# A change to a kernel

A Trainium2 kernel in raw Bass. Each change is traced through the code before it is run; then its result is given, and at the end why.

## The inputs

From the reference program:

~~~python
kernel_name = 'mk_perceiver_d2_seqx_r4_64f019'
~~~

The reference program's inputs, by name, type and shape:

~~~text
x: float32 [16, 64, 256]
ctx_1024: float32 [16, 256, 256]
mask_BxS2_ik0: int32 [16, 256]
L0_xattn_ln_l_w: float32 [256]
L0_xattn_ln_l_b: float32 [256]
L0_xattn_ln_c_w: float32 [256]
L0_xattn_ln_c_b: float32 [256]
L0_xattn_Wq: float32 [256, 1024]
L0_xattn_Wkv: float32 [256, 2048]
L0_xattn_Wo: float32 [1024, 256]
L0_xattn_bo: float32 [256]
L0_attn_wq: float32 [256, 64]
L0_attn_bq: float32 [64]
L0_attn_wqc: float32 [64, 128]
L0_attn_bqc: float32 [128]
L0_attn_wqr: float32 [256, 128]
L0_attn_bqr: float32 [128]
L0_attn_wkv: float32 [256, 64]
L0_attn_bkv: float32 [64]
L0_attn_wkr: float32 [256, 128]
L0_attn_bkr: float32 [128]
L0_attn_wkc: float32 [64, 128]
L0_attn_bkc: float32 [128]
L0_attn_wv: float32 [64, 256]
L0_attn_bv: float32 [256]
L0_attn_wo: float32 [256, 256]
L0_attn_bo: float32 [256]
L0_ffn_ln1_g: float32 [256]
L0_ffn_ln1_b: float32 [256]
L0_ffn_ln2_g: float32 [256]
L0_ffn_ln2_b: float32 [256]
L0_ffn_Wq: float32 [256, 256]
L0_ffn_Wk: float32 [256, 256]
L0_ffn_Wv: float32 [256, 256]
L0_ffn_Wo: float32 [256, 256]
L0_ffn_Wg: float32 [256, 8]
L0_ffn_W1: float32 [8, 256, 1024]
L0_ffn_b1: float32 [8, 1024]
L0_ffn_W2: float32 [8, 1024, 256]
L0_ffn_b2: float32 [8, 256]
L1_xattn_Wq: float32 [256, 256]
L1_xattn_bq: float32 [256]
L1_xattn_Wk: float32 [256, 256]
L1_xattn_bk: float32 [256]
L1_xattn_Wv: float32 [256, 256]
L1_xattn_bv: float32 [256]
L1_xattn_Wo: float32 [256, 256]
L1_xattn_bo: float32 [256]
L1_attn_W_Q: float32 [256, 256]
L1_attn_W_K: float32 [256, 256]
L1_attn_W_V: float32 [256, 256]
L1_attn_W_O: float32 [256, 256]
L1_ffn_k0: bool [512, 1024]
L1_ffn_k1: bool [1024, 1024]
L1_ffn_k2: bool [1024, 256]
L1_ffn_s0: float32 []
L1_ffn_s1: float32 []
L1_ffn_s2: float32 []
~~~

## The kernel

This version passes the check below. Parts that the changes do not touch are left out, as marked.

~~~python
from contextlib import ExitStack
import numpy as np
import concourse.bass as bass
from concourse import mybir
F32 = mybir.dt.float32
F32R = mybir.dt.float32r
BF16 = mybir.dt.bfloat16
U8 = mybir.dt.uint8
U32 = mybir.dt.uint32
I32 = mybir.dt.int32
ALU = mybir.AluOpType
ACT = mybir.ActivationFunctionType
AX_X = mybir.AxisListType.X
P = 128
B, N, D, S = 16, 64, 256, 256
T = B * N // P
KD = D // P
H = 16
INNER = 1024
VW = 66
XVW = 18
E, F = 8, 1024
FT = F // P
BT = 256
# ... lines 25 to 36 left out
def build(nc, a, out):
    with ExitStack() as ctx:
# ... lines 39 to 45 left out
        def sem(name):
            return ctx.enter_context(nc.semaphore(name))
        ps = ctx.enter_context(nc.psum_tensor("ps", [P, 8, 512], F32))
# ... lines 49 to 112 left out
        slotf = sb("slotf", [P, T, 2])
# ... lines 114 to 117 left out
        before = sb("before", [P, P], BF16)
# ... lines 119 to 124 left out
        class X0:
            cin = sb("x0cin", [P, 2, 4, D])
            cn = sb("x0cn", [P, 4, D])
            lat = sb("x0lat", [P, D])
# ... lines 129 to 140 left out
            attT = sb("x0attT", [P, 8, P])
# ... lines 142 to 146 left out
            wo = sb("x0wo", [P, 8, D])
# ... lines 148 to 150 left out
        class SB:
            hT = sb("sa_hT", [P, KD, P])
            cqkvT = sb("cqkvT", [P, P])
            rope = sb("rope", [P, 4, P])
# ... lines 155 to 163 left out
            attT = sb("sa_attT", [P, KD, P])
# ... lines 165 to 175 left out
        yg = [nc.alloc_sbuf_tensor_at(f"yg{i}", [P, 2, D], F32, offset=yg_at + 8 * D * i) for i in range(4)]
        xg_at = at[0]
        xg = [sb(f"xg{i}", [P, 2, D]) for i in range(2)]
        xT_hi = [sb(f"moe_xT_hi{i}", [P, KD, BT], F32R) for i in range(2)]
        xT_lo = [sb(f"moe_xT_lo{i}", [P, KD, BT], F32R) for i in range(2)]
# ... lines 181 to 188 stand in the diff
        eh_hi = [sb(f"eh_hi{i}", [P, 512], F32R) for i in range(3)]
        eh_lo = [sb(f"eh_lo{i}", [P, 512], F32R) for i in range(2)] + eh_lo
        assert at[0] <= u_at
# ... lines 192 to 207 left out
        class X1:
# ... lines 209 to 220 left out
            attT = sb("x1attT", [P, KD, P])
# ... lines 222 to 287 left out
        def routed(span, n):
            return span == 0 and n < 2 * T and is_ffn(n)
# ... lines 290 to 297 left out
        for _n in range(-2, 2 * T + 2):
# ... lines 299 to 332 left out
        class Ring:
            def __init__(self, banks, fills, by_dve, fill, by_act_sem, by_dve_sem, more_by_dve=()):
# ... lines 335 to 343 left out
            def wait_emptied(self, eng, t, k):
                eng.wait_ge(*self.emptied[self.at[t, k]])
            def wait_filled(self, eng, t, k):
                eng.wait_ge(self.fill, self.at[t, k] + 1)
# ... lines 348 to 351 left out
        class SA:
            fill = sem("sa_fill")
            by_act = sem("sa_by_act")
            by_dve = sem("sa_by_dve")
# ... lines 356 to 360 left out
            rope = sem("sa_rope")
# ... lines 362 to 370 left out
        class C0:
            fill, by_act, by_dve = SA.fill, SA.by_act, SA.by_dve
# ... lines 373 to 378 left out
            scores = sem("c0_scores")
            exp = sem("c0_exp")
            clip = sem("c0_clip")
            pv = sem("c0_pv")
# ... lines 383 to 386 left out
        FILLS = [(("x0", 0), k) for k in ("cT0", "cT1", "K0", "K1", "lat", "K2", "K3", "q0", "q1", "A00", "A01", "A10", "A11", "v0", "v1", "A20", "A21", "A30", "A31")]
        for t in range(T):
            nxt = t + 1 < T
            FILLS += [(("x0", t), f"v{i}") for i in range(2, 4)]
            FILLS += [(("x0", t + 1), k) for k in ("cT0", "cT1", "lat") if nxt]
            FILLS += [(("x0", t), f"v{i}") for i in range(4, 8)]
            if nxt:
                FILLS += [(("x0", t + 1), k) for k in ("q0", "q1", "A00", "A01")] + [(("x0", t), "T0")]
# ... lines 395 to 401 stand in the diff
            X1_FILLS += [(("x1", t - 1), "T")] * (t > 0) + [(("x1", t + 1), "lat"), (("x1", t + 1), "k0")] + [(("x1", t - 1), "y")] * (t > 0)
            X1_FILLS += [(("x1", t), "neg1"), (("x1", t + 1), "k1"), (("x1", t + 1), "q"), (("x1", t + 1), "v0"), (("x1", t + 1), "v1")]
        _lo = 2 * T
        X1_FILLS += [(_lo, "hT"), (_lo, "k"), (("x1", T - 2), "pv"), (("x1", T - 1), "neg0"), (("x1", T - 2), "T"), (_lo, "q"), (_lo, "v"), (_lo + 1, "hT"),
                     (("x1", T - 2), "y"), (("x1", T - 1), "neg1"), (_lo + 1, "k"), (_lo + 1, "q"), (_lo + 1, "v"), (_lo + 2, "hT"), (_lo + 2, "k"),
                     (("x1", T - 1), "pv"), (("x1", T - 1), "T"), (_lo + 2, "q"), (("x1", T - 1), "y")]
# ... lines 408 to 414 stand in the diff
                    return [(m, k)] if routed(_lo, m) else []
                def _ff(kind, *which):
                    return [(("ff", t), kind) for t in which] if _lo else []
                FILLS += _at(_n, "neg")
                if _lo and _n >= _hi - 3:
                    if _n == _hi - 3:
                        FILLS += _at(_n + 2, "k", "q") + _at(_n - 1, "pv") + _ff("T", 0, 1) + _at(_n + 2, "v") + _at(_n - 1, "T", "y") + _ff("T", 2, 3)
                    else:
                        f = 3 * (_n - _hi + 2)
                        FILLS += _ff("h", f, f + 1) + _at(_n - 1, "pv") + _ff("h", *range(f + 2, min(f + 3, FT))) + _ff("T", 4, 5) * (_n == _hi) + _at(_n - 1, "T", "y")
                    continue
                FILLS += _at(_n + 2, *(("lat", "rope", "qkc") if is_mla(_n + 2) else ("k", "q") if not _lo or _n > _lo else ())) + _at(_n - 1, "pv")
                _early = mla_pair(_n + 2)
                FILLS += _routed(_n - 3, "router") + _at(_n + 2, "v") + _at(_n + 3, "hT") * _early + _at(_n - 1, "T", "y")
                FILLS += _at(_n + 3, "hT") * (not _early) + _routed(_n - 2, "mT") + _routed(_n - 3, "rank")
# ... lines 430 to 436 stand in the diff
        def bank_of(t, k):
            return RS.bank(("x0", t), k)
        def wait_emptied(eng, t, k):
            RS.wait_emptied(eng, ("x0", t), k)
        def wait_filled(eng, t, k):
            RS.wait_filled(eng, ("x0", t), k)
        def wait_bank(pe, t, k):
            RS.wait_free(pe, ("x0", t), k)
        S_BANK, PV_BANK = (4, 5), 6
        def pe_x0(pe):
            g = X0
            def fill_cT(t, i):
# ... lines 449 to 454 left out
                last.then_inc(C0.fill, 1)
            def fill_lat(t):
                pe.wait_ge(ln_done, 2 * t + 2)
                wait_bank(pe, t, "lat")
                dst = bank_of(t, "lat")
                for i in range(KD):
                    last = nc.tensor.transpose(dst[:, i * P:i * P + P], g.lat[:, i * P:i * P + P], ident)
                last.then_inc(C0.fill, 1)
            def fill_q(t, i):
                if i == 0:
                    if t == 0:
                        pe.wait_ge(ld["x0q"], 16)
                    wait_emptied(pe, t, "lat")
# ... lines 468 to 474 left out
                last.then_inc(C0.fill, 1)
            def fill_K(i):
# ... lines 477 to 484 left out
                last.then_inc(C0.fill, 1)
            def fill_A(t, gr):
                pg, kc = divmod(gr, KD)
                if gr == 0:
                    if t == 0:
                        wait_emptied(pe, 0, "K2")
                        wait_emptied(pe, 0, "K3")
                    wait_emptied(pe, t, "q0")
                if gr == 2:
                    wait_emptied(pe, t, "q1")
                for par in range(2):
                    wait_bank(pe, t, f"A{gr}{par}")
                for j in range(4):
                    for par in range(2):
# ... lines 499 to 501 left out
                        if j == 3:
                            last.then_inc(C0.fill, 1)
            def fill_v(t, i):
                tok, half = i // 2, i % 2
# ... lines 506 to 516 left out
                last.then_inc(C0.fill, 1)
            def scores(t, u):
# ... lines 519 to 530 left out
                last.then_inc(C0.scores, 1)
            def values(t, pg):
# ... lines 533 to 547 left out
                last.then_inc(C0.pv, 1)
            def fill_T(t, pg):
# ... lines 550 to 554 left out
                last.then_inc(C0.fill, 1)
            def fill_y(t):
                if t == 0:
                    pe.wait_ge(ld["x0o"], 16)
                wait_emptied(pe, t, "T0")
                wait_emptied(pe, t, "T1")
                wait_bank(pe, t, "y")
# ... lines 562 to 567 stand in the diff
            fill_K(1)
            fill_lat(0)
            fill_K(2)
# ... lines 571 to 579 left out
            for t in range(T):
# ... lines 581 to 594 left out
                if nxt:
# ... lines 596 to 599 left out
                    fill_T(t, 0)
                    fill_A(t + 1, 1)
                    fill_v(t + 1, 0)
                    fill_A(t + 1, 2)
                    fill_T(t, 1)
# ... lines 605 to 611 stand in the diff
                wait_filled(act, t, "cT0")
                nc.scalar.activation(g.cT[:, 0, :], bank_of(t, "cT0"), ACT.Identity, bias=vec("ln_c_b", 0), scale=vec("ln_c_w", 0)).then_inc(C0.by_act, 1)
            def lat(t):
                wait_filled(act, t, "lat")
                for i in range(KD):
                    last = nc.scalar.activation(g.latT[:, i, :], bank_of(t, "lat")[:, i * P:i * P + P], ACT.Identity,
                                                bias=vec("ln_l_b", i), scale=vec("ln_l_w", i))
                last.then_inc(C0.by_act, 1)
            def q(t):
                wait_filled(act, t, "q0")
                nc.scalar.activation(g.qT[:, 0:4, :], bank_of(t, "q0"), ACT.Copy).then_inc(C0.by_act, 1)
            def K(i):
                wait_filled(act, 0, f"K{i}")
                nc.scalar.activation(g.wkT[:, 2 * i:2 * i + 2, :], bank_of(0, f"K{i}"), ACT.Copy).then_inc(C0.by_act, 1)
            def A_upper(t, gr):
                pg, kc = divmod(gr, KD)
                for par in range(2):
                    wait_filled(act, t, f"A{gr}{par}")
                    nc.scalar.activation(g.A_hi[:, kc, :, pg, par, :, :].rearrange("p b j n -> p j b n"),
                                         bank_of(t, f"A{gr}{par}").rearrange("p (j b n) -> p j b n", j=4, b=2), ACT.Copy).then_inc(C0.A_hi, 1)
            def v(t, i):
                wait_filled(act, t, f"v{i}")
                nc.scalar.activation(g.v[:, i // 2, 0:8, 0:64], bank_of(t, f"v{i}").rearrange("p (h d) -> p h d", h=8), ACT.Copy).then_inc(C0.by_act, 1)
            def exp(t, u):
                act.wait_ge(C0.scores, 8 * t + u + 1)
                nc.scalar.activation(g.pT[:, u, :], ps[:, S_BANK[u % 2], :], ACT.Exp, scale=64.0 ** -0.5).then_inc(C0.exp, 1)
            def attT(t):
                wait_filled(act, t, "T0")
                nc.scalar.activation(g.attT[:, 0:4, :], bank_of(t, "T0"), ACT.Copy).then_inc(C0.by_act, 1)
# ... lines 641 to 696 left out
        def dve_x0(dve):
            g = X0
            def norm(t, part):
                xt = x[:, t, :]
# ... lines 701 to 707 left out
                elif part == 2:
                    if t > 0:
                        wait_filled(dve, t - 1, "lat")
# ... lines 711 to 715 left out
            def cT(t):
                wait_filled(dve, t, "cT1")
                nc.vector.tensor_scalar(g.cT[:, 1, :], bank_of(t, "cT1"), vec("ln_c_w", 1), vec("ln_c_b", 1), ALU.mult, ALU.add).then_inc(C0.by_dve, 1)
            def cT_split(t):
                wait_emptied(dve, t, "cT0")
                wait_emptied(dve, t, "cT1")
# ... lines 722 to 724 left out
            def q(t):
                wait_filled(dve, t, "q1")
                nc.vector.tensor_copy(g.qT[:, 4:8, :], bank_of(t, "q1")).then_inc(C0.by_dve, 1)
            def K(i):
                wait_filled(dve, 0, f"K{i}")
                nc.vector.tensor_copy(g.wkT[:, 2 * i:2 * i + 2, :], bank_of(0, f"K{i}")).then_inc(C0.by_dve, 1)
            def A_lower(t, gr):
                pg, kc = divmod(gr, KD)
                for par in range(2):
                    dve.wait_ge(C0.A_hi, 8 * t + 2 * gr + par + 1)
                    nc.vector.tensor_tensor(g.A_lo[:, kc, :, pg, par, :, :].rearrange("p b j n -> p j b n"),
                                            bank_of(t, f"A{gr}{par}").rearrange("p (j b n) -> p j b n", j=4, b=2),
                                            g.A_hi[:, kc, :, pg, par, :, :].rearrange("p b j n -> p j b n").bitcast(F32), ALU.subtract).then_inc(C0.by_dve, 1)
            def v(t, i):
                wait_filled(dve, t, f"v{i}")
                nc.vector.tensor_copy(g.v[:, i // 2, 8:16, 0:64], bank_of(t, f"v{i}").rearrange("p (h d) -> p h d", h=8)).then_inc(C0.by_dve, 1)
            def attend(t, pg):
                n = 2 * t + pg
                dve.wait_ge(C0.pv, n + 1)
                pv = ps[:, PV_BANK:PV_BANK + 2, 0:4 * VW].rearrange("p a (j d) -> p a j d", j=4)
                nc.vector.reciprocal(g.rinv[:, :, :], pv[:, :, :, 64]).then_inc(C0.rinv, 1)
                dve.wait_ge(C0.rinv, n + 1)
                nc.vector.tensor_tensor(g.att[:, 4 * pg:4 * pg + 4, :].rearrange("p j (a d) -> p a j d", a=2), pv[:, :, :, 0:64],
                                        g.rinv[:, :, :].rearrange("p a (j o) -> p a j o", o=1).broadcast_to((P, 2, 4, 64)), ALU.mult).then_inc(C0.att, 1)
# ... lines 749 to 759 stand in the diff
            dve.sem_inc(rn_rstd, 2)
            norm(0, 0)
            dve.wait_ge(ld["x"], 16)
            norm(0, 1)
            norm(0, 2)
# ... lines 765 to 787 left out
            for t in range(T):
# ... lines 789 to 805 left out
                if nxt:
# ... lines 807 to 811 left out
                    attT(t)
                    v(t + 1, 1)
                    A_lower(t + 1, 3)
# ... lines 815 to 821 stand in the diff
            def clip(t, u):
                pool.wait_ge(C0.exp, 8 * t + u + 1)
                nc.gpsimd.tensor_scalar(g.pT[:, u, :], g.pT[:, u, :], high, low, ALU.min, ALU.max).then_inc(C0.clip, 1)
# ... lines 825 to 839 left out
        class C1:
            fill, by_act, by_dve = SA.fill, SA.by_act, SA.by_dve
# ... lines 842 to 857 left out
            def wait_emptied(eng, t, k):
                RS.wait_emptied(eng, ("x1", t), k)
            def wait_filled(eng, t, k):
                RS.wait_filled(eng, ("x1", t), k)
# ... lines 862 to 864 left out
        def pe_x1(pe):
            g = X1
            def fill_cT(t, i):
# ... lines 868 to 872 left out
                last.then_inc(C1.fill, 1)
            def fill_lat(t):
                pe.wait_ge(rn_done, ROW_BASE["x1"] + t + 1)
                R1.wait_free(pe, t, "lat")
                for i in range(KD):
                    last = nc.tensor.transpose(R1.bank(t, "lat")[:, i * P:i * P + P], h[:, i * P:i * P + P], ident)
                last.then_inc(C1.fill, 1)
            def fill_q(t):
                R1.wait_emptied(pe, t, "lat")
# ... lines 882 to 886 left out
                last.then_inc(C1.fill, 1)
            def fill_k(t, i):
                if i == 0:
# ... lines 890 to 893 left out
                    R1.wait_emptied(pe, t, "cT1")
# ... lines 895 to 899 left out
                last.then_inc(C1.fill, 1)
            def fill_v(t, i):
                R1.wait_free(pe, t, f"v{i}")
                for j in range(2):
                    tok = 2 * i + j
                    for k in range(KD):
                        for n, (m, w) in enumerate(((g.cT_hi, g.w_hi), (g.cT_hi, g.w_lo), (g.cT_lo, g.w_hi))):
                            last = nc.tensor.matmul(R1.bank(t, f"v{i}")[:, j * D:j * D + D], m[:, k, tok * P:tok * P + P], w[:, k, 1, :],
                                                    start=(k == 0 and n == 0), stop=(k == KD - 1 and n == 2))
                last.then_inc(C1.fill, 1)
# ... lines 910 to 916 left out
            def scores(t, b):
# ... lines 918 to 933 left out
            def fill_neg(t, b):
                pe.wait_ge(C1.neg, 2 * t + b + 1)
                R1.wait_free(pe, t, f"neg{b}")
                nc.tensor.transpose(R1.bank(t, f"neg{b}")[:, 0:N].bitcast(BF16), g.neg[b][:, :, :].rearrange("p r c -> p (r c)"), identb[:, :]).then_inc(C1.fill, 1)
# ... lines 938 to 964 left out
                            last = nc.tensor.matmul(R1.bank(t, "pv")[64 * b:64 * b + 64, hd * XVW:hd * XVW + XVW],
                                                    g.pT[:, b, kt, r, hf, par * N:par * N + N], g.v[t % 2][:, 2 * b + kt, hd, :],
                                                    start=(kt == 0), stop=(kt == 1), skip_group_check=True)
                if half == 1:
                    last.then_inc(C1.fill, 1)
            def fill_T(t):
# ... lines 971 to 973 left out
                    last = nc.tensor.transpose(R1.bank(t, "T")[:, i * P:i * P + P], g.att[:, i * P:i * P + P], ident)
                last.then_inc(C1.fill, 1)
            def fill_y(t):
# ... lines 977 to 1014 left out
        def act_x1(act):
# ... lines 1016 to 1021 left out
            def lat(t):
                R1.wait_filled(act, t, "lat")
                nc.scalar.activation(g.latT[:, :, :], R1.bank(t, "lat")[:, 0:D], ACT.Copy).then_inc(C1.by_act, 1)
# ... lines 1025 to 1027 left out
            def v(t):
                R1.wait_filled(act, t, "v0")
                nc.scalar.activation(g.v[t % 2][:, 0:2, :, 0:16], R1.bank(t, "v0").rearrange("p (k h d) -> p k h d", k=2, d=16), ACT.Copy).then_inc(C1.by_act, 1)
# ... lines 1031 to 1040 left out
            def attT(t):
# ... lines 1042 to 1063 left out
        def dve_x1(dve):
# ... lines 1065 to 1068 left out
            def norm(t):
                if t > 0:
                    R1.wait_filled(dve, t - 1, "lat")
                row_apply(dve, t, x[:, t, :], [h[:, :]], "x1")
# ... lines 1073 to 1084 left out
            def v(t):
                R1.wait_filled(dve, t, "v1")
                nc.vector.tensor_copy(g.v[t % 2][:, 2:4, :, 0:16], R1.bank(t, "v1").rearrange("p (k h d) -> p k h d", k=2, d=16)).then_inc(C1.by_dve, 1)
            def maximum(t, b):
                n = 2 * t + b
                dve.wait_ge(C1.s_ps, n + 1)
                nc.vector.tensor_reduce(g.max[:, b, :, :], Q1.rearrange("p r (f k) -> p r f k", f=2), AX_X, ALU.max).then_inc(C1.max, 1)
                dve.wait_ge(C1.max, n + 1)
                if t > 0:
                    R1.wait_filled(dve, t - 1, f"neg{b}")
                nc.vector.tensor_scalar(g.neg[b][:, :, 0:2], g.max[:, b, :, :], -1.0, None, ALU.mult).then_inc(C1.neg_hi, 1)
                dve.wait_ge(C1.neg_hi, n + 1)
                nc.vector.scalar_tensor_tensor(g.neg[b][:, :, 2:4], g.max[:, b, :, :], -1.0, g.neg[b][:, :, 0:2], ALU.mult, ALU.subtract).then_inc(C1.neg, 1)
            def attend(t):
# ... lines 1099 to 1101 left out
                pv = R1.bank(t, "pv")[:, 0:H * XVW].rearrange("p (h d) -> p h d", h=H)
# ... lines 1103 to 1106 left out
            def residual(t):
                xt = x[:, t, :]
                R1.wait_filled(dve, t, "y")
                nc.vector.tensor_tensor(xt, R1.bank(t, "y")[:, 0:D], xt, ALU.add).then_inc(C1.by_dve, 1)
                R1.wait_emptied(dve, t, "y")
                nc.vector.tensor_tensor(xt, xt, rows[:, 2, :], ALU.add).then_inc(C1.x_done, 1)
                dve.wait_ge(C1.x_done, t + 1)
                idx = X1_ROWS["attn", t]
                row_statistics(dve, xt, idx % 2, idx)
# ... lines 1116 to 1157 left out
        def pe_self(pe, span, last):
# ... lines 1159 to 1162 left out
            def fill_hT(n):
                pe.wait_ge(rn_done, ROW_APPLIED[n])
                RS.wait_free(pe, n, "hT")
                for k in range(KD):
                    last = nc.tensor.transpose(RS.bank(n, "hT")[:, k * P:k * P + P], h[:, k * P:k * P + P], ident)
                last.then_inc(SA.fill, 1)
            def fill_lat(n):
                RS.wait_emptied(pe, n, "hT")
                RS.wait_free(pe, n, "lat")
                for k in range(KD):
                    last = nc.tensor.matmul(RS.bank(n, "lat")[:, 0:P], w_mla[:, k, 0:P], g.hT[:, k, :], start=(k == 0), stop=(k == 1))
                last.then_inc(SA.fill, 1)
            def fill_rope(n):
                RS.wait_free(pe, n, "rope")
                for i in range(4):
                    for k in range(KD):
                        last = nc.tensor.matmul(RS.bank(n, "rope")[:, i * P:i * P + P], w_mla[:, k, P + i * P:2 * P + i * P], g.hT[:, k, :],
                                                start=(k == 0), stop=(k == 1))
                last.then_inc(SA.fill, 1)
            def fill_qkc(n):
                RS.wait_emptied(pe, n, "lat")
                RS.wait_free(pe, n, "qkc")
                for i in range(2):
                    last = nc.tensor.matmul(RS.bank(n, "qkc")[:, i * P:i * P + P], w_mlac[:, i * P:i * P + P], g.cqkvT[:, :], start=True, stop=True)
                last.then_inc(SA.fill, 1)
            def fill_qk(n, what):
                if what == "k":
                    RS.wait_emptied(pe, n, "hT")
                RS.wait_free(pe, n, what)
# ... lines 1192 to 1195 left out
                last.then_inc(SA.fill, 1)
            def fill_v(n):
                RS.wait_free(pe, n, "v")
                if ITEMS[n][0] == "mla":
                    last = nc.tensor.matmul(RS.bank(n, "v")[:, 0:D], g.cqkvT[:, :], w_mlac[:, 2 * P:2 * P + D], start=True, stop=True)
                else:
                    for k in range(KD):
                        last = nc.tensor.matmul(RS.bank(n, "v")[:, 0:D], g.hT[:, k, :], square(n)[:, k, 2, :], start=(k == 0), stop=(k == 1))
                last.then_inc(SA.fill, 1)
            def scores(n):
# ... lines 1206 to 1215 left out
                if mla:
                    pe.wait_ge(SA.rope, ITEMS[n][1] + 1)
                else:
                    RS.wait_emptied(pe, n, "k")
                RS.wait_emptied(pe, n, "qkc" if mla else "q")
# ... lines 1221 to 1232 left out
            def fill_neg(n):
                pe.wait_ge(SA.neg, n + 1)
                RS.wait_free(pe, n, "neg")
                nc.tensor.transpose(RS.bank(n, "neg")[:, 0:N].bitcast(BF16), g.neg[:, :, :].rearrange("p r c -> p (r c)"), identb[:, :]).then_inc(SA.fill, 1)
# ... lines 1237 to 1257 left out
            def fill_pv(n, hf):
                if hf == 0:
                    pe.wait_ge(SA.exp, n + 1)
                    RS.wait_emptied(pe, n, "v")
                    RS.wait_free(pe, n, "pv")
# ... lines 1263 to 1267 left out
                        last = nc.tensor.matmul(RS.bank(n, "pv")[rows_b, hd * XVW:hd * XVW + XVW], g.pT[rows_b, r, at_p:at_p + N], g.v[n % 3][rows_b, hd, :],
                                                start=True, stop=True, skip_group_check=True)
                if hf == 1:
                    last.then_inc(SA.fill, 1)
            def fill_T(n):
                RS.wait_emptied(pe, n, "pv")
                RS.wait_free(pe, n, "T")
                for k in range(KD):
                    last = nc.tensor.transpose(RS.bank(n, "T")[:, k * P:k * P + P], g.att[:, k * P:k * P + P], ident)
                last.then_inc(SA.fill, 1)
            def fill_y(n):
# ... lines 1279 to 1283 left out
                last.then_inc(SA.fill, 1)
            def fill_mT(n):
# ... lines 1286 to 1289 left out
                last.then_inc(SA.fill, 1)
            def fill_router(n):
                RS.wait_emptied(pe, n, "mT")
                RS.wait_free(pe, n, "router")
                for k in range(KD):
                    last = nc.tensor.matmul(RS.bank(n, "router")[:, 0:E], g.mT[:, k, :], wg[:, k, 0:E], start=(k == 0), stop=(k == 1))
                last.then_inc(SA.fill, 1)
            def fill_rank(n):
                t = ITEMS[n][1]
                pe.wait_ge(MO.picked, 2 * t + 2)
                RS.wait_free(pe, n, "rank")
                dst = RS.bank(n, "rank")
                nc.tensor.matmul(dst[:, 0:E], before[:, :], picked[:, t, :], start=True, stop=(t == 0))
                if t > 0:
                    nc.tensor.matmul(dst[:, 0:E], ones[:, :], picked_to[:, t - 1, :], start=False, stop=True)
                nc.tensor.matmul(dst[:, E:2 * E], ones[:, :], picked_to[:, t, :], start=True, stop=True, skip_group_check=True).then_inc(SA.fill, 1)
# ... lines 1306 to 1315 stand in the diff
                pe.wait_ge(pool_setup, 7)
# ... lines 1317 to 1323 stand in the diff
                fill_rope(lo)
                x0_values(T - 1, 1)
                fill_qkc(lo)
# ... lines 1327 to 1333 stand in the diff
                t = T - 1
                fill_hT(lo)
                x1_scores(t, 0)
# ... lines 1337 to 1354 left out
                x1_pv(t, 0)
                x1_pv(t, 1)
                scores(lo)
# ... lines 1358 to 1364 stand in the diff
                if span == 1 and n >= hi - 3:
                    f = 3 * (n - hi + 2)
                    if ahead:
                        scores(n + 1)
# ... lines 1369 to 1404 left out
                else:
# ... lines 1406 to 1412 left out
                    if front and not begun:
                        fill_qk(n + 2, "q")
# ... lines 1415 to 1429 stand in the diff
                if early:
                    fill_hT(n + 3)
                if back:
                    fill_T(n - 1)
                if here:
                    exponents(n)
                if back:
                    fill_y(n - 1)
                if not early and n + 3 < hi:
# ... lines 1439 to 1450 stand in the diff
            g = SB
            def hT(n):
                RS.wait_filled(act, n, "hT")
                bank = RS.bank(n, "hT")
                if ITEMS[n][0] == "ffn":
                    for k in range(KD):
                        last = nc.scalar.activation(g.hT[:, k, :], bank[:, k * P:k * P + P], ACT.Identity, bias=vec("ln1_b", k), scale=vec("ln1_g", k))
                else:
                    last = nc.scalar.activation(g.hT[:, :, :], bank[:, 0:D].rearrange("p (k n) -> p k n", k=KD), ACT.Copy)
                last.then_inc(SA.by_act, 1)
            def lat(n):
                RS.wait_filled(act, n, "lat")
                nc.scalar.activation(g.cqkvT[:, :], RS.bank(n, "lat")[:, 0:P], ACT.Gelu, bias=vec("bqkv")).then_inc(SA.by_act, 1)
            def qkc(n):
                RS.wait_filled(act, n, "qkc")
                bank = RS.bank(n, "qkc")
                for par in range(2):
                    nc.scalar.activation(g.qbd[n % 3][:, 0, :, par, :], bank[:, 0:P].rearrange("p (b n) -> p b n", b=2), ACT.Gelu,
                                         bias=bqc_par[:, par:par + 1], scale=par_of[:, par:par + 1])
                nc.scalar.activation(g.kT[n % 3][:, 0, :], bank[:, P:2 * P], ACT.Gelu, bias=vec("bkc")).then_inc(SA.by_act, 1)
            def rope(n):
                act.wait_ge(SA.roped, ITEMS[n][1] + 1)
                for par in range(2):
                    nc.scalar.activation(g.qbd[n % 3][:, 1, :, par, :], g.rope[:, 0, :].rearrange("p (b n) -> p b n", b=2), ACT.Gelu, scale=par_of[:, par:par + 1])
                nc.scalar.activation(g.kT[n % 3][:, 1, :], g.rope[:, 2, :], ACT.Gelu).then_inc(SA.rope, 1)
# ... lines 1476 to 1481 left out
            def v(n):
                RS.wait_filled(act, n, "v")
                nc.scalar.activation(g.v[n % 3][:, :, 0:16], RS.bank(n, "v")[:, 0:D].rearrange("p (h d) -> p h d", h=H), ACT.Copy).then_inc(SA.by_act, 1)
# ... lines 1485 to 1490 left out
            def attT(n):
# ... lines 1492 to 1504 left out
            if span == 0:
                act.wait_ge(SA.tables, 2)
                hT(lo)
                last(T - 1)
                lat(lo)
# ... lines 1510 to 1515 stand in the diff
                t = T - 1
                hT(lo)
# ... lines 1518 to 1525 left out
                v(lo + 1)
                hT(lo + 2)
# ... lines 1528 to 1534 stand in the diff
                if span == 1 and n > hi - 3:
                    f = 3 * (n - hi + 2)
# ... lines 1537 to 1571 left out
        def self_begin(dve, span):
# ... lines 1573 to 1575 left out
            if span == 1:
                R1.wait_filled(dve, T - 1, "lat")
            stage, t = ITEMS[SPANS[span][0]]
            row_apply(dve, t, x[:, t, :], [h[:, :]], stage)
        def dve_self(dve, span, last):
            lo, hi = SPANS[span]
            g = SB
            def norm(n):
                stage, t = ITEMS[n]
                if n > lo:
                    RS.wait_filled(dve, n - 1, "hT")
                row_apply(dve, t, x[:, t, :], [u[:, t, :], h[:, :]] if stage == "ffn" else [h[:, :]], stage)
            def rotate(n):
                RS.wait_filled(dve, n, "rope")
                cos, sin = cst[:, C_COS:C_COS + P], cst[:, C_SIN:C_SIN + P]
                for i, (bias, tab) in enumerate((("bqr", cos), ("bqs", sin), ("bkr", cos), ("bks", sin))):
                    last = nc.vector.scalar_tensor_tensor(g.rope[:, i, :], RS.bank(n, "rope")[:, i * P:i * P + P], vec(bias), tab, ALU.add, ALU.mult)
                last.then_inc(SA.by_dve, 1)
                RS.wait_emptied(dve, n, "rope")
                nc.vector.tensor_tensor(g.rope[:, 0, :], g.rope[:, 0, :], g.rope[:, 1, :], ALU.add)
                nc.vector.tensor_tensor(g.rope[:, 2, :], g.rope[:, 2, :], g.rope[:, 3, :], ALU.add).then_inc(SA.roped, 1)
            def v(n):
                RS.wait_filled(dve, n, "v")
                nc.vector.tensor_copy(g.v[n % 3][:, :, 0:16], RS.bank(n, "v")[:, 0:D].rearrange("p (h d) -> p h d", h=H)).then_inc(SA.by_dve, 1)
            def k(n):
                RS.wait_filled(dve, n, "k")
                nc.vector.tensor_copy(g.kT[n % 3][:, :, :], RS.bank(n, "k")[:, 0:D].rearrange("p (k n) -> p k n", k=KD)).then_inc(SA.by_dve, 1)
            def maximum(n):
                dve.wait_ge(SA.s_ps, n + 1)
                nc.vector.tensor_reduce(g.max[:, :, :], QS[:, :, 0:D].rearrange("p r (f k) -> p r f k", f=4), AX_X, ALU.max).then_inc(SA.max, 1)
                dve.wait_ge(SA.max, n + 1)
                if n > lo:
                    RS.wait_filled(dve, n - 1, "neg")
                nc.vector.tensor_scalar(g.neg[:, :, 0:4], g.max[:, :, :], -1.0, None, ALU.mult).then_inc(SA.neg_hi, 1)
                dve.wait_ge(SA.neg_hi, n + 1)
                nc.vector.scalar_tensor_tensor(g.neg[:, :, 4:8], g.max[:, :, :], -1.0, g.neg[:, :, 0:4], ALU.mult, ALU.subtract).then_inc(SA.neg, 1)
            def attend(n):
                RS.wait_filled(dve, n, "pv")
                if n > lo:
                    RS.wait_filled(dve, n - 1, "T")
                pv = RS.bank(n, "pv")[:, 0:H * XVW].rearrange("p (h d) -> p h d", h=H)
                nc.vector.reciprocal(g.rinv[:, :], pv[:, :, 16]).then_inc(SA.rinv, 1)
                dve.wait_ge(SA.rinv, n + 1)
                nc.vector.tensor_tensor(g.att[:, :].rearrange("p (h d) -> p h d", h=H), pv[:, :, 0:16],
                                        g.rinv[:, :].rearrange("p (h o) -> p h o", o=1).broadcast_to((P, H, 16)), ALU.mult).then_inc(SA.by_dve, 1)
            def residual(n):
                stage, t = ITEMS[n]
                dst = u[:, t, :] if stage == "ffn" else x[:, t, :]
                RS.wait_filled(dve, n, "y")
                if stage == "mla":
                    dve.wait_ge(SA.x_bias, t + 1)
                nc.vector.tensor_tensor(dst, RS.bank(n, "y")[:, 0:D], dst, ALU.add).then_inc(SA.by_dve, 1)
                RS.wait_emptied(dve, n, "y")
                idx = ROWS[NEXT[stage], t]
                row_statistics(dve, dst, idx % 2, idx)
            def moe_norm(n):
                t = ITEMS[n][1]
                dve.wait_ge(SA.x_done, t + 1)
                row_apply(dve, t, u[:, t, :], [u[:, t, :]], "moe")
            if span == 0:
# ... lines 1636 to 1648 stand in the diff
                t = T - 1
                x1_maximum(t, 0)
                k(lo)
                x1_attend(t - 1)
                norm(lo + 1)
                x1_maximum(t, 1)
                norm(lo + 2)
                x1_residual(t - 1)
                k(lo + 1)
                k(lo + 2)
# ... lines 1659 to 1665 stand in the diff
                    ff_norm(dve, 1)
                if ahead:
                    maximum(n + 1)
# ... lines 1669 to 1677 stand in the diff
                    attend(n - 1)
                if span == 1 and n == hi - 3:
                    for i in range(2):
# ... lines 1681 to 1689 left out
                final = n - hi if span == 0 else None
# ... lines 1691 to 1698 left out
                if routed(span, n - 2) and final != 1:
                    moe_norm(n - 2)
                if final == -2:
                    find_slots(dve, 0)
                    find_slots(dve, 1)
# ... lines 1704 to 1719 stand in the diff
                if span == 0 and n in (3, 5, 7, 9):
                    expert_lower(dve, (n - 3) // 4, (n - 3) % 4)
                if span == 1 and n == hi - 3:
# ... lines 1723 to 1768 left out
        class MO:
            top = sem("mo_top")
            route = sem("mo_route")
            picked = sem("mo_picked")
            slot = sem("mo_slot")
# ... lines 1774 to 1780 stand in the diff
            gate = sem("mo_gate")
            gT_ps = sem("mo_gT_ps")
            gT = sem("mo_gT")
# ... lines 1784 to 1788 left out
            xT_ps = sem("mo_xT_ps")
# ... lines 1790 to 1809 left out
        def each(v, shape):
            return v.broadcast_to((P,) + shape)
        def expert_of(shape):
            return each(cst[:, C_IOTA:C_IOTA + E].rearrange("p (o e) -> p o e", o=1), shape)
        def route_start(dve):
            iota = cst[:, C_IOTA:C_IOTA + E]
            nc.vector.tensor_tensor(less[:, :, :], each(iota.rearrange("p (e o) -> p e o", o=1), (E, E)), expert_of((E, E)), ALU.is_gt).then_inc(MO.route, 1)
            nc.vector.memset(block_end[:, :], float(BT)).then_inc(MO.route, 1)
            nc.vector.memset(next_block[:, :], float(E)).then_inc(MO.route, 1)
            nc.vector.tensor_scalar(block_off[:, :], iota, float(BT), None, ALU.mult).then_inc(MO.route, 1)
            nc.vector.tensor_scalar(end_slot[:, :], iota, float(BT), float(BT), ALU.mult, ALU.add).then_inc(MO.route, 1)
        def route_rank(dve, n):
            t = ITEMS[n][1]
            rank, count = (RS.bank(n, "rank")[:, i * E:i * E + E] for i in range(2))
            RS.wait_filled(dve, n, "rank")
            dve.wait_ge(MO.route, ROUTE[t, "opens"] - 1)
            nc.vector.tensor_tensor(opens[:, t, :], count, block_end[:, :], ALU.is_gt).then_inc(MO.route, 1)
            nc.vector.tensor_tensor(over[:, :], rank, block_end[:, :], ALU.is_ge).then_inc(MO.route, 1)
            nc.vector.tensor_tensor(slot_e[:, :], rank, block_off[:, :], ALU.add).then_inc(SA.by_dve, 1)
        def number_slots(dve):
            nc.vector.tensor_copy(slot_no[:, 0:E], cst[:, C_IOTA:C_IOTA + E]).then_inc(MO.slot_no, 1)
            for i in range(5):
                w = E << i
                dve.wait_ge(MO.slot_no, i + 1)
                nc.vector.tensor_scalar(slot_no[:, w:2 * w], slot_no[:, 0:w], float(w), None, ALU.add).then_inc(MO.slot_no, 1)
# ... lines 1835 to 1844 stand in the diff
            if a is not None:
                dve.wait_ge(MO.route, ROUTE[t, "opens"])
                nc.vector.tensor_tensor(oless[:, :, :], less[:, :, :], each(opens[:, t:t + 1, :], (E, E)), ALU.mult).then_inc(MO.route, 1)
            if b is not None:
                RS.wait_filled(dve, b, "router")
# ... lines 1850 to 1853 left out
            if b is not None:
                dve.wait_ge(MO.top, TOP[s, "top"])
                nc.vector.max_index(topi[:, s, :], top[:, s, :], logit).then_inc(SA.by_dve, 1)
# ... lines 1857 to 1859 left out
            if b is not None:
                RS.wait_emptied(dve, b, "router")
                nc.vector.tensor_copy(topf[:, s, :], topi[:, s, 0:2]).then_inc(MO.top, 1)
            if a is not None:
                dve.wait_ge(MO.route, ROUTE[t, "block_id"])
                nc.vector.scalar_tensor_tensor(moved[:, :], block_id[:, :], float(BT), end_slot[:, :], ALU.mult, ALU.subtract).then_inc(MO.route, 1)
            if b is not None:
                dve.wait_ge(MO.top, TOP[s, "topf"])
                nc.vector.tensor_tensor(pick[:, s, :, :], expert_of((2, E)), each(topf[:, s, :].rearrange("p (i o) -> p i o", o=1), (2, E)),
                                        ALU.is_equal).then_inc(MO.top, 1)
# ... lines 1870 to 1878 left out
            if a is not None:
                dve.wait_ge(MO.route, ROUTE[t, "over_moved"])
                RS.wait_emptied(dve, a, "rank")
# ... lines 1882 to 1884 left out
                nc.vector.scalar_tensor_tensor(block_end[:, :], opens[:, t, :], float(BT), block_end[:, :], ALU.mult, ALU.add).then_inc(MO.route, 1)
# ... lines 1886 to 1893 left out
            if a is not None:
                dve.wait_ge(MO.route, ROUTE[t, "slot_e"])
                dve.wait_ge(MO.top, TOP[t, "pick"])
                nc.vector.tensor_tensor(pslot[:, t, :, :], pick[:, t, :, :], each(slot_e[:, :].rearrange("p (o e) -> p o e", o=1), (2, E)), ALU.mult).then_inc(MO.route, 1)
# ... lines 1898 to 1900 left out
                nc.vector.tensor_reduce(slotf[:, t, :], pslot[:, t, :, :], AX_X, ALU.add).then_inc(MO.route, 1)
                dve.wait_ge(MO.route, ROUTE[t, "slotf"])
                nc.vector.tensor_copy(slot[:, 2 * t:2 * t + 2], slotf[:, t, :]).then_inc(MO.slot, 1)
        NP = FT // 2
        XT_BANK, O_BANK = 3, (4, 6)
        FIRST_BANK = 4
# ... lines 1907 to 1932 left out
        def pe_moe(pe, x1_cT):
# ... lines 1934 to 1950 left out
            def rows_T(b):
# ... lines 1952 to 1956 left out
                last.then_inc(MO.xT_ps, 1)
# ... lines 1958 to 2172 left out
        class FF:
# ... lines 2174 to 2176 left out
            xT_ps = sem("ff_xT_ps")
# ... lines 2178 to 2455 left out
        def _(act):
            act.wait_ge(ld["const"], 32)
            x0_attT = act_x0(act)
# ... lines 2459 to 2465 left out
        def _(dve):
            x0 = dve_x0(dve)
# ... lines 2468 to 2474 left out
        def _(pe):
            pe.wait_ge(ld["const"], 32)
            x0 = pe_x0(pe)
# ... lines 2478 to 2485 left out
def _tables(i):
# ... lines 2487 to 2498 left out
    half = lambda v: np.concatenate([v[64:], v[:64]])
# ... lines 2500 to 2527 left out
~~~

## The check

Each version is built for the chip and then run in the instruction-level simulator with its race detector on. The run must end, and the outputs must be finite and agree with the reference within bounds. A version can fail by a data race, a semaphore race, a deadlock, NaN or inf, wrong values, a read of memory that it has not written, or a refusal by the build. The simulator fills memory that was never written with NaN and refuses most reads of bytes that still belong to an earlier tile.

## Change 1, to the kernel above

~~~diff
--- before.py
+++ after.py
@@ -181,8 +181,9 @@
         b2 = sb("b2", [P, D])
         eh_lo_at = at[0]
         eh_lo = [sb("eh_lo2", [P, 512], F32R)]
-        hot = [nc.alloc_sbuf_tensor_at(f"hot{i}", [P, 2, BT], F32, offset=o) for i, o in enumerate(
-            [xg_at + 8 * D * i for i in (0, 1, 2, 4, 5)] + [eh_lo_at])]
+        hot = [nc.alloc_sbuf_tensor_at(f"hot{i}", [P, BT], F32, offset=o) for i, o in enumerate(
+            [xg_at + 4 * D * i for i in (0, 1, 2, 3, 4, 5, 8, 9, 10, 11)])]
+        hot_too = nc.alloc_sbuf_tensor_at("hot_too", [P, BT], F32, offset=eh_lo_at)
         slot_no = nc.alloc_sbuf_tensor_at("slot_no", [P, BT], F32, offset=xg_at + 8 * D * 3)
         end_moe, at[0] = at[0], h1_at
         eh = [sb(f"eh{i}", [P, 512]) for i in range(3)]
@@ -395,7 +396,8 @@
                 FILLS += [(("x0", t + 1), k) for k in ("A10", "A11", "v0", "A20", "A21")] + [(("x0", t), "T1")]
                 FILLS += [(("x0", t + 1), k) for k in ("v1", "A30", "A31")] + [(("x0", t), "y")]
             else:
-                FILLS += [(0, "hT"), (("x0", t), "T0"), (0, "lat"), (0, "rope"), (0, "qkc"), (0, "v"), (("x0", t), "T1"), (1, "hT"), (("x0", t), "y")]
+                FILLS += [(0, "hT"), (("x0", t), "T0"), (0, "lat"), (0, "rope"), (0, "qkc"), (0, "v"), (("x0", t), "T1"), (1, "hT"),
+                          (("x0", t), "y"), (1, "lat"), (1, "rope"), (("x0", t), "y2"), (1, "qkc"), (1, "v"), (2, "hT")]
         X1_FILLS = [(("x1", 0), k) for k in ("cT0", "cT1", "k0", "k1", "v0", "v1", "lat", "q")]
         for t in range(T - 1):
             X1_FILLS += [(("x1", t + 1), "cT0"), (("x1", t + 1), "cT1")] + [(("x1", t - 1), "pv")] * (t > 0) + [(("x1", t), "neg0")]
@@ -408,7 +410,7 @@
         for _lo, _hi in SPANS:
             if _lo:
                 FILLS += X1_FILLS
-            for _n in range(_lo - (0 if _lo else 1), _hi + (1 if _lo else 4)):
+            for _n in range(_lo, _hi + (1 if _lo else 4)):
                 def _at(m, *kinds):
                     return [(m, k) for k in kinds if _lo <= m < _hi]
                 def _routed(m, k):
@@ -430,7 +432,7 @@
         _more = [(n, "v") for n, (k, _) in enumerate(ITEMS) if k == "mla"] + [(n, k) for n, k in FILLS if k[0] == "A"]
         _more += [(("ff", t), "T") for t in range(6)]
         _more += [(("x1", t), k) for t in range(T) for k in ("cT0", "q", "k1")]
-        RS = Ring([ps[:, i, :] for i in range(4)], FILLS, ("cT1", "q1", "K1", "K3", "v1", "v3", "v5", "v7", "T1", "rope", "k", "pv", "y", "router", "rank"),
+        RS = Ring([ps[:, i, :] for i in range(4)], FILLS, ("cT1", "q1", "K1", "K3", "v1", "v3", "v5", "v7", "T1", "rope", "k", "pv", "y", "y2", "router", "rank"),
                   SA.fill, SA.by_act, SA.by_dve, _more)
         QS = ps[:, 4:8, :]
         last_fill = [max(n for n in range(len(FILLS)) if n % 4 == i) for i in range(4)]
@@ -562,6 +564,13 @@
                 for k in range(8):
                     last = nc.tensor.matmul(bank_of(t, "y")[:, 0:D], g.attT[:, k, :], g.wo[:, k, :], start=(k == 0), stop=(k == 7))
                 last.then_inc(C0.fill, 1)
+            def fill_y_half(t, what):
+                half = ("y", "y2").index(what)
+                wait_emptied(pe, t, f"T{half}")
+                wait_bank(pe, t, what)
+                for k in range(4):
+                    last = nc.tensor.matmul(bank_of(t, what)[:, 0:D], g.attT[:, 4 * half + k, :], g.wo[:, 4 * half + k, :], start=(k == 0), stop=(k == 3))
+                last.then_inc(C0.fill, 1)
             fill_cT(0, 0)
             fill_cT(0, 1)
             fill_K(0)
@@ -605,7 +614,7 @@
                     fill_v(t + 1, 1)
                     fill_A(t + 1, 3)
                     fill_y(t)
-            return values, fill_T, fill_y
+            return values, fill_T, fill_y_half
         def act_x0(act):
             g = X0
             def cT(t):
@@ -749,11 +758,15 @@
             def attT(t):
                 wait_filled(dve, t, "T1")
                 nc.vector.tensor_copy(g.attT[:, 4:8, :], bank_of(t, "T1")).then_inc(C0.by_dve, 1)
-            def residual(t):
+            def add_y(t, what):
+                wait_filled(dve, t, what)
+                if what == "y2":
+                    wait_emptied(dve, t, "y")
+                nc.vector.tensor_tensor(x[:, t, :], bank_of(t, what)[:, 0:D], x[:, t, :], ALU.add).then_inc(C0.by_dve, 1)
+            def residual(t, what="y"):
                 xt = x[:, t, :]
-                wait_filled(dve, t, "y")
-                nc.vector.tensor_tensor(xt, bank_of(t, "y")[:, 0:D], xt, ALU.add).then_inc(C0.by_dve, 1)
-                wait_emptied(dve, t, "y")
+                add_y(t, what)
+                wait_emptied(dve, t, what)
                 nc.vector.tensor_tensor(xt, xt, rows[:, 0, :], ALU.add).then_inc(C0.x_done, 1)
                 dve.wait_ge(C0.x_done, t + 1)
                 row_statistics(dve, xt, t % 2, ROW_BASE["mla"] + t)
@@ -815,7 +828,7 @@
                     residual(t)
                 if t == 1:
                     self_tables(dve)
-            return attend, attT, residual
+            return attend, attT, add_y, residual
         def pool_x0(pool):
             g = X0
             low, high = float(np.exp(np.float32(-11.0))), float(np.exp(np.float32(11.0)))
@@ -1306,10 +1319,10 @@
             def place(t):
                 pe.wait_ge(MO.hot, t + 1)
                 for k in range(KD):
-                    for i in range(2):
-                        last = nc.tensor.matmul(ps[:, FIRST_BANK + k, 0:BT], u[:, t, k * P:k * P + P], hot[t % len(hot)][:, i, :],
-                                                start=(t == 0 and i == 0), stop=(t == T - 1 and i == 1), skip_group_check=True)
-                last.then_inc(MO.placed if t < T - 1 else MO.xT_ps, 1)
+                    last = nc.tensor.matmul(ps[:, FIRST_BANK + k, 0:BT], u[:, t, k * P:k * P + P], hot[t][:, :],
+                                            start=(t == 0), stop=(t == T - 1), skip_group_check=True)
+                if t == T - 1:
+                    last.then_inc(MO.xT_ps, 1)
             pe.wait_ge(SA.ready, span + 1)
             if span == 0:
                 pe.wait_ge(ld["wg"], 16)
@@ -1317,7 +1330,7 @@
                 pe.wait_ge(SA.tables, 2)
                 pe.wait_ge(ld["mla"], 160)
                 pe.wait_ge(ld["sq0"], 64)
-                x0_values, x0_T, x0_y = last
+                x0_values, x0_T, x0_y_half = last
                 fill_hT(lo)
                 x0_T(T - 1, 0)
                 fill_lat(lo)
@@ -1327,7 +1340,14 @@
                 fill_v(lo)
                 x0_T(T - 1, 1)
                 fill_hT(lo + 1)
-                x0_y(T - 1)
+                x0_y_half(T - 1, "y")
+                fill_lat(lo + 1)
+                scores(lo)
+                fill_rope(lo + 1)
+                x0_y_half(T - 1, "y2")
+                fill_qkc(lo + 1)
+                fill_v(lo + 1)
+                fill_hT(lo + 2)
             else:
                 pe.wait_ge(ld["sq1"], 64)
                 x1_scores, x1_pv, x1_neg, x1_T, x1_exponents, x1_y = last
@@ -1358,7 +1378,7 @@
                 x1_T(t)
                 fill_qk(lo + 2, "q")
                 x1_y(t)
-            for n in range(lo - (1, 0)[span], hi + (4, 1)[span]):
+            for n in range(lo, hi + (4, 1)[span]):
                 here, ahead, front, back = lo <= n < hi, lo <= n + 1 < hi, n + 2 < hi, lo <= n - 1 < hi
                 if here:
                     fill_neg(n)
@@ -1415,15 +1435,13 @@
                     if back:
                         fill_pv(n - 1, 1)
                 final = n - hi if span == 0 else -1
+                if routed(span, n - 3):
+                    fill_router(n - 3)
+                if final == 1:
+                    place(2)
                 if final == 2:
                     place(4)
-                if routed(span, n - 3):
-                    fill_router(n - 3)
-                if final == 0:
-                    place(0)
-                if final == 1:
-                    place(2)
-                    place(3)
+                    place(5)
                 if front:
                     fill_v(n + 2)
                 early = mla_pair(n + 2)
@@ -1439,12 +1457,15 @@
                     fill_hT(n + 3)
                 if routed(span, n - 2):
                     fill_mT(n - 2)
-                if final == 0:
-                    place(1)
                 if routed(span, n - 3):
                     fill_rank(n - 3)
+                if final == 0:
+                    place(0)
+                    place(1)
+                if final == 1:
+                    place(3)
             if span == 0:
-                for t in range(5, T):
+                for t in range(6, T):
                     place(t)
         def act_self(act, span, last):
             lo, hi = SPANS[span]
@@ -1510,6 +1531,10 @@
                 qkc(lo)
                 rope(lo)
                 hT(lo + 1)
+                lat(lo + 1)
+                qkc(lo + 1)
+                hT(lo + 2)
+                rope(lo + 1)
             else:
                 act.wait_ge(pool_setup, 9)
                 x1_neg, x1_attT, x1_exps = last
@@ -1528,7 +1553,7 @@
                 x1_exps(t, 1)
                 x1_attT(t)
                 q(lo + 2)
-            for n in range(lo - (1, 0)[span], hi + (2, 1)[span]):
+            for n in range(lo, hi + (2, 1)[span]):
                 here, front, back = lo <= n < hi, n + 2 < hi, lo <= n - 1 < hi
                 if here:
                     neg(n)
@@ -1636,13 +1661,18 @@
                 self_begin(dve, span)
             dve.wait_ge(SA.ready, span + 1)
             if span == 0:
-                x0_attend, x0_attT, x0_residual = last
+                x0_attend, x0_attT, x0_add_y, x0_residual = last
                 rotate(lo)
                 x0_attend(T - 1, 1)
                 v(lo)
                 norm(lo + 1)
                 x0_attT(T - 1)
-                x0_residual(T - 1)
+                norm(lo + 2)
+                x0_add_y(T - 1, "y")
+                maximum(lo)
+                rotate(lo + 1)
+                x0_residual(T - 1, "y2")
+                v(lo + 1)
             else:
                 dve_ff_start(dve)
                 x1_maximum, x1_attend, x1_residual = last
@@ -1659,7 +1689,7 @@
                 x1_attend(t)
                 maximum(lo)
                 x1_residual(t)
-            for n in range(lo - (1, 0)[span], hi + (4, 1)[span]):
+            for n in range(lo, hi + (4, 1)[span]):
                 ahead, front, back = lo <= n + 1 < hi, n + 2 < hi, lo <= n - 1 < hi
                 if span == 1 and n == hi - 3:
                     ff_norm(dve, 0)
@@ -1669,9 +1699,9 @@
                 if span == 1 and n > hi - 3:
                     ff_split(dve, 3 * (n - hi + 2))
                 if is_mla(n + 2):
-                    rotate(n + 2)
                     if mla_pair(n + 2):
                         norm(n + 3)
+                    rotate(n + 2)
                 elif front and (span == 0 or n > lo):
                     k(n + 2)
                 if back:
@@ -1704,16 +1734,17 @@
                 if back:
                     residual(n - 1)
                 if final == 2:
-                    find_slots(dve, 5)
+                    find_slots(dve, 6)
                 if routed(span, n - 3):
                     route_rank(dve, n - 3)
+                if final == 1:
+                    find_slots(dve, 5)
                 if final == -1:
                     find_slots(dve, 2)
                     find_slots(dve, 3)
                 if final == 0:
                     find_slots(dve, 4)
                 if final == 3:
-                    find_slots(dve, 6)
                     find_slots(dve, 7)
                 if span == 0 and n == 4:
                     number_slots(dve)
@@ -1774,7 +1805,7 @@
             spread = sem("mo_spread")
             slot_no = sem("mo_slot_no")
             hot = sem("mo_hot")
-            placed = sem("mo_placed")
+            hot_too = sem("mo_hot_too")
             owner = sem("mo_owner")
             b1x = sem("mo_b1x")
             exp = sem("mo_exp")
@@ -1835,10 +1866,11 @@
         def find_slots(dve, t):
             dve.wait_ge(MO.slot_no, 6)
             dve.wait_ge(MO.route, ROUTE[t, "slotf"])
-            if t >= len(hot):
-                dve.wait_ge(MO.placed, t - len(hot) + 1)
-            nc.vector.tensor_tensor(hot[t % len(hot)][:, :, :], each(slot_no[:, :].rearrange("p (o s) -> p o s", o=1), (2, BT)),
-                                    each(slotf[:, t, :].rearrange("p (i o) -> p i o", o=1), (2, BT)), ALU.is_equal).then_inc(MO.hot, 1)
+            if t > 0:
+                dve.wait_ge(MO.hot, t)
+            nc.vector.tensor_scalar(hot_too[:, :], slot_no[:, :], slotf[:, t, 1:2], None, ALU.is_equal).then_inc(MO.hot_too, 1)
+            dve.wait_ge(MO.hot_too, t + 1)
+            nc.vector.scalar_tensor_tensor(hot[t][:, :], slot_no[:, :], slotf[:, t, 0:1], hot_too[:, :], ALU.is_equal, ALU.add).then_inc(MO.hot, 1)
         def route_slot_top(dve, a, b):
             t, s = (ITEMS[n][1] if n is not None else None for n in (a, b))
             logit = RS.bank(b, "router")[:, 0:E] if b is not None else None
~~~

### Trace

1. Hunks, in order.
   - `hot`: six [P,2,BT] tiles become ten [P,BT] tiles. `hot_too` is new at `eh_lo_at`.
   - FILLS: the last x0 group gains y2 and the fills of the old trip _n = -1. The loop now starts at `_lo`.
   - Ring: "y2" joins the DVE-emptied kinds.
   - PE x0: `fill_y_half` is new and is returned.
   - DVE x0: `add_y` is new and `residual` takes a name.
   - `place`: one matmul per k, with `MO.placed` gone.
   - PE, ACT and DVE self: trip n = -1 is unrolled into the prologue. Place and find calls move, and norm(n+3) goes ahead of rotate(n+2).
   - MO: `placed` goes and `hot_too` comes. `find_slots` becomes two instructions.

2. Addresses. `4*D*i` is 1024·i and BT·4 is 1024 bytes. The tiles sit at 0..5 KiB and 8..11 KiB, and each is 1 KiB long. `slot_no` at 8·256·3 = 6144 occupies 6144–7168. Index 5 ends at 6144 and index 6 starts at 8192, so no tile meets it. The old hot tiles covered 0–6144 and 8192–12288, so nothing new is touched there. `hot_too` takes 1024 of the 2048 bytes of `eh_lo2`, formerly hot[5]. T = 16·64/128 = 8, so hot[0..7] are used out of ten. No `hot[t]` tile is reused.

3. Does FILLS match PE issue order? Relative indices: hT0=0, T0=1, lat0=2, rope0=3, qkc0=4, v0=5, T1=6, hT1=7, y=8, lat1=9, rope1=10, y2=11, qkc1=12, v1=13, hT2=14, neg0=15. PE issues hT(lo), T0, lat, rope, values, qkc, v, T1, hT1, y, lat1, scores(0), rope1, y2, qkc1, v1, hT2, then neg(0). Scores and values are not ring fills. The orders agree. The old trip -1 gave lat1, rope1, qkc1, v1, hT2 and nothing else, so none is lost or doubled.

4. Emptying order by engine. The DVE kinds are rope0, v0, T1, y, rope1, y2, v1. DVE code runs rotate(0), attend, v(0), norm(1), attT, norm(2), add_y(y), maximum(0), rotate(1), residual(y2), v(1). They match. ACT kinds are hT0, T0, lat0, qkc0, hT1, lat1, qkc1, hT2. ACT runs exactly that, with rope(0) and rope(1) outside the ring. Each count therefore belongs to its own fill.

5. Can the prologue deadlock?
   - y (8) needs bank owner qkc0 emptied, which ACT does early.
   - y also needs T0 emptied; ACT does that second.
   - lat1 (9) needs v0 emptied; DVE does that before norm(1).
   - scores(0) needs `SA.rope` >= 1 and qkc0; ACT rope(0) comes before hT(1).
   - rope1 (10) needs T1 emptied, which is attT.
   - y2 (11) needs hT1 emptied, and qkc1 (12) needs y emptied.
   - DVE norm(2) waits for fill hT1, which needs norm(1) only.
   - maximum(0) waits for scores(0), which needs only DVE calls that stand before maximum(0).
   - hT2 (14) needs norm(2) and rope1 emptied.
   
   Every chain points backward.

6. Single-buffered operands.
   - `g.rope`: rotate(1) overwrites what ACT rope(0) reads. rotate(1) waits for fill rope1, issued after scores(0), which waited `SA.rope` >= 1. The skill page on TensorE states matmuls complete in program order, so this holds.
   - `cqkvT`: ACT lat(1) waits for lat1, issued after qkc0 and v0 read it.
   - `g.hT`: ACT hT(2) waits for hT2, issued after lat1 and rope1 read it.
   - `h`: norm(2) waits for fill hT1.

7. Is QS free at scores(0)? Banks 6 and 7 are read by x0 attend(T-1,1), and banks 4 and 5 by exp. fill_T(T-1,1) transposes what attend produces and stands before scores(0); values consumes the exps. The exact waits in those lines are left out. The printed dataflow puts both before scores(0), as T1 was issued earlier in the old order too. Whether SB `max` and `neg` share bytes with X0 `attT` or `wo` lies in left-out allocation lines. No printed line shows it.

8. The split output projection. y sums heads k 0..3 after T0; y2 sums k 4..7 after T1. Both have their own start and stop. add_y("y") adds to x. The y2 call waits for y emptied, a completion semaphore on the first add, before reading x again. The bias waits for y2 emptied. The sum is all eight products plus bias; `ld["x0o"]` was already waited for by fill_y(0).

9. `find_slots`. `hot_too` for t is written after `MO.hot` >= t, so the previous reader has completed. The second instruction waits `MO.hot_too` >= t+1. The result is (slot==s0) + (slot==s1), equal to the sum of the two old matmuls' matrices. Operands are SBUF fp32 with [P,1] fp32 scalars, legal for VectorE. MO.hot still rises by one per t, in order 0..7.

10. Is slotf ready at each find? The calls are now: -2: 0,1; -1: 2,3; 0: 4; 1: 5; 2: 6; 3: 7. Rank for item n-3 comes in trip n, so slots for n-4 follow one trip later. The route_slot_top call is left out. The old calls 4 at final 0 and 7 at final 3 fit item hi-4 = ffn 4 through hi-1 = ffn 7. Then slotf 5 is made at final 1 and slotf 6 at final 2. find(5) follows route_rank at final 1. find(6) stands after the residual, beyond where the slot work is expected. No cycle is shown.

11. PE places: final 0: 0,1; final 1: 2, then 3; final 2: 4,5; after the loop 6,7. The start flag is at t=0 and the order ascends. place(0) follows the last pv, whose exp wait frees QS. place(5) waits for find(5), which waits for rank(hi-2), issued by PE at final 1 before place(3). DVE's final 2 router is filled before place(4). There is no cycle. u tiles 4 and 5 are normalised on DVE before their hot increments.

12. Reuse afterwards. `xT_ps` is incremented on place(7)'s last matmul, after every read of hot. The old code kept hot[0] and hot[1] in xg live for t=6,7, so loads into xg were already held that late. Removing `MO.placed` removes only the reuse wait, and no `hot[t]` tile is reused. The later one-slot ring shift is absorbed by the computed `at` and `last_fill`.

13. Weighing. The riskiest moved access is rotate(1) into `g.rope`, closed by scores(0) standing before fill_rope(1). Next is hot_too's reuse, closed by `MO.hot` >= t. The remaining doubt is in left-out overlays and slot timing. The forecast is that the check is passed.

Verdict before the run: it passes the check (chance of passing: 81 in 100).

### Result

The version passed the check. It also gave the right result on a Trainium2 chip.

## Why change 1 passed

A near version failed with a data race:

~~~text
RaceCondition: Single-core race (core 0)
WRITE(hot_too_199) without proper synchronization with prior op READ(hot_too_199) which is DVE instruction #673, but this WRITE is only synchronized with DVE instructions through #672.
[cut]
~~~

From that version to this one:

~~~diff
--- before.py
+++ after.py
@@ -1867,4 +1867,6 @@
             dve.wait_ge(MO.slot_no, 6)
             dve.wait_ge(MO.route, ROUTE[t, "slotf"])
+            if t > 0:
+                dve.wait_ge(MO.hot, t)
             nc.vector.tensor_scalar(hot_too[:, :], slot_no[:, :], slotf[:, t, 1:2], None, ALU.is_equal).then_inc(MO.hot_too, 1)
             dve.wait_ge(MO.hot_too, t + 1)
~~~

The easiest place to break is `hot_too`, one [P,BT] tile rewritten for all eight t. In `find_slots` the `tensor_scalar` writes it and the `scalar_tensor_tensor` reads it. `dve.wait_ge(MO.hot_too, t + 1)` orders that read after its write. The next call's write over that read is ordered by `if t > 0: dve.wait_ge(MO.hot, t)`, because the reader itself increments `MO.hot`, once per t.

The near version lacks exactly those two lines. Its message says that a WRITE of `hot_too_199` is unsynchronized with the READ in DVE instruction #673 and is ordered only through #672. Likely #673 is one call's `scalar_tensor_tensor` and #672 its `tensor_scalar`, reached through the `MO.hot_too` wait; the message does not name the opcodes or t. The rule comes from the message: the checker wants conflicting accesses ordered, by a wait or an explicit drain, even between two Vector instructions. The Trainium skill's VectorE page warns of stale same-engine read-after-write; harm on a chip without the wait is not run.

The other risk, `rotate(lo + 1)` overwriting `g.rope`, is held because `scores(lo)`, which waits on `SA.rope`, precedes `fill_rope(lo + 1)`.

The trace in hindsight. The forecast was right. Step 9 decided it: it names the `MO.hot` wait as what protects `hot_too`, and the near run confirms that. Step 13 ranks `g.rope` above it; both are closed by printed lines.

Step 5 is false in "which needs norm(1) only": `fill_hT` also does `RS.wait_free`. hT1 is fill 7, so fill 3 (rope0) must be emptied, and PE issues it after T1, which needs `attend`. Those DVE calls all precede norm(2), so no cycle follows. Step 8 is loose in "heads k 0..3": `attend` puts two 64-wide heads in each 128-wide chunk k, so y sums eight heads and y2 the other eight; the total over the eight chunks is unchanged.

Steps 7 and 10 rested on left-out overlays, waits and the `route_slot_top` calls; the pass settles both for the checker. No step tested `hot_too`'s earlier use of `eh_lo2` bytes against the later writes of `eh_lo`; the pass settles that too.

To carry over. When a change routes every iteration through one shared scratch tile, check that a wait or an explicit drain orders two pairs: the reader after the writer, and the next iteration's writer after the previous reader, even if all are Vector instructions.
